# A change to a kernel

A Trainium2 kernel in raw Bass. Each change is traced through the code before it is run; then its result is given, and at the end why.

## The inputs

From the reference program:

~~~python
kernel_name = 'mk_adaln_ffn_d4_seqx_r8_df92a4'
~~~

The reference program's inputs, by name, type and shape:

~~~text
x: float32 [128, 32, 128]
cond_1024: float32 [128, 128]
L0_cond_W1: float32 [128, 128]
L0_cond_b1: float32 [128]
L0_cond_W2: float32 [128, 128]
L0_cond_b2: float32 [128]
L0_ffn_norm_scale: float32 [128]
L0_ffn_w_router: float32 [8, 128]
L0_ffn_w_up: float32 [8, 704, 128]
L0_ffn_w_down: float32 [8, 128, 352]
L1_cond_Wx: float32 [128, 512]
L1_cond_Wh: float32 [128, 512]
L1_cond_b: float32 [512]
L1_ffn_w_gate: float32 [384, 128]
L1_ffn_w_up: float32 [384, 128]
L1_ffn_w_down: float32 [128, 384]
L2_cond_weight: float32 [128, 128]
L2_ffn_rhs: float32 [128, 128]
L3_cond_W: float32 [128, 256]
L3_cond_b: float32 [128]
L3_cond_alpha: float32 [128]
L3_ffn_Wg: float32 [8, 128]
L3_ffn_W1: float32 [8, 128, 512]
L3_ffn_W2: float32 [8, 256, 128]
~~~

## The kernel

This version passes the check below. Parts that the changes do not touch are left out, as marked.

~~~python
from contextlib import ExitStack
import concourse.bass as bass
from concourse import mybir
F32 = mybir.dt.float32
F32R = mybir.dt.float32r
I32 = mybir.dt.int32
BF16 = mybir.dt.bfloat16
ALU = mybir.AluOpType
ACT = mybir.ActivationFunctionType
X = mybir.AxisListType.X
P = 128
S = 32
E = 8
BS = 4
NB = S // BS
N = BS * P
T = S * P
H0 = 352
H1 = 384
H3 = 256
CH0 = [(0, 128), (128, 128), (256, 96)]
CAP = int(T * 2 * 1.25 / E)
MAGIC = 1.5 * 2.0 ** 23
MAGIC16 = 192.0
Q16 = 32767.0
TINY = 1e-12
STEPS_OF = [8, 12, 12]
STEP0 = [0, 8, 20]
CHUNKS = len(STEPS_OF)
NT = [2 * n + 7 for n in STEPS_OF]
ROWS4 = [-(-n // 4) for n in NT]
TID0 = [4 * sum(ROWS4[:c]) for c in range(CHUNKS)]
GROUPS = [(c, TID0[c] + 4 * g, min(4, NT[c] - 4 * g)) for c in range(CHUNKS) for g in range(ROWS4[c])]
TILES = [(c, first + j, g, j) for g, (c, first, n) in enumerate(GROUPS) for j in range(n)]
NTT = len(TILES)
# ... lines 36 to 43 stand in the diff
    for _j in range(STEPS_OF[_c - 1]):
        SLOT_OF[STEP0[_c - 1] + _j] = CHUNK_TILE[_c] + 10 + 2 * _j
STEP_AT = {slot: step for step, slot in SLOT_OF.items()}
GROUP_AT = {n - 2: g for g, n in enumerate(FIRST_TILE)}
PART_AT = {SLOT_OF[s] - 2: p for p, (c, s, n) in enumerate(PARTS) if s in SLOT_OF}
COMBINE_AT = [(at - (2 if PARTS[p][2] == 4 and k == 0 else 1), p, k) for at, p in PART_AT.items() for k in range(2)]
TAIL = [s for s in range(S) if s not in SLOT_OF]
TAIL_PARTS = {s: p for p, (c, s, n) in enumerate(PARTS) if s not in SLOT_OF}
SLOTS = max(NTT, max(STEP_AT)) + 2
TURNED = []
for _n in range(-2, SLOTS):
    TURNED += [("g", GROUP_AT[_n])] if _n in GROUP_AT else []
    TURNED += [("x", PART_AT[_n])] if _n in PART_AT else []
TURNED += [("x", p) for p in TAIL_PARTS.values()]
TURN = {what: k for k, what in enumerate(TURNED)}
WCOL = 2176
DOWN0 = 4 * H0
STEPS3 = [16, 12, 4]
STEP03 = [0, 16, 28]
CHUNKS3 = len(STEPS3)
NT3 = [2 * n + 7 for n in STEPS3]
ROWS43 = [-(-n // 4) for n in NT3]
TID03 = [4 * sum(ROWS43[:c]) for c in range(CHUNKS3)]
GROUPS3 = [(c, TID03[c] + 4 * g, min(4, NT3[c] - 4 * g)) for c in range(CHUNKS3) for g in range(ROWS43[c])]
TILES3 = [(c, first + j, g, j) for g, (c, first, n) in enumerate(GROUPS3) for j in range(n)]
NTT3 = len(TILES3)
NSLOT3 = 4 * len(GROUPS3)
FIRST3 = [n for n, (c, t, g, j) in enumerate(TILES3) if j == 0]
CHUNK_TILE3 = [sum(NT3[:c]) for c in range(CHUNKS3 + 1)]
GROUP3_AT = {n - 2: g for g, n in enumerate(FIRST3)}
CHUNK3_OF = [c for c in range(CHUNKS3) for _ in range(STEPS3[c] // BS)]
QUAD3_AT = {CHUNK_TILE3[c + 1] + 12 + 8 * j: STEP03[c] // BS + j for c in range(CHUNKS3 - 1) for j in range(STEPS3[c] // BS)}
QUAD3_AT = {n: q for n, q in QUAD3_AT.items() if n < NTT3 + 3}
ROUTE_AT = {(STEP03[c] + STEPS3[c]) // BS + 2: c for c in range(CHUNKS3 - 1)}
MOST3 = max(STEPS3)
WCOL3 = 1536
DOWN3 = 4 * H3
GATHERS = [n for c, s, n in PARTS] + [BS] * NB
RING = 4
# ... lines 83 to 89 left out
CHUNK_OF = [c for c in range(CHUNKS) for _ in range(STEPS_OF[c] // BS)]
def columns(parts):
    at, out = 0, {}
# ... lines 93 to 98 left out
def gathers_through(i):
    return 32 * sum(GATHERS[j] for j in range(i % RING, i + 1, RING))
# ... lines 101 to 105 left out
def mixer_kernel(nc, x, params, consts, wx, bl, w_up, w_down, l1w, w1, w2, out):
    ctx = ExitStack()
    with ctx:
# ... lines 109 to 134 left out
        cnt = keep("cnt", [P, 7, E])
# ... lines 136 to 167 left out
        def gate_at(s, g, steps_in=1):
            first, second, both = ((GV[0], GV[1], GV[2]), (Z, TP, Y))[(s - TAIL[0]) // 2 % 2]
# ... lines 170 to 183 left out
        down_at = wall_e[:, :, DOWN0:].rearrange("p e (c z d) -> p e c z d", c=3, z=2)
        down_raw = raw_e[:, :, DOWN0:].rearrange("p e (c z d) -> p e c z d", c=3, z=2)
        xrows = [nc.dram_tensor(f"xrows{c}", (NT[c] * P, ROW), F32).ap() for c in range(CHUNKS)]
        yrows = [nc.dram_tensor(f"yrows{c}", (NT[c] * P, P), F32).ap() for c in range(CHUNKS)]
# ... lines 188 to 234 left out
        (zeros_set, idx_done, tids_done, turned, turned_hi, turned_lo,
         ht_mm, ht_hi_done, ht_lo_done, half_done, y_done, x1_done) = map(sem, [
             "zeros_set", "idx_done", "tids_done", "turned",
             "turned_hi", "turned_lo", "ht_mm", "ht_hi_done", "ht_lo_done", "half_done", "y_done", "x1_done"])
        scattered = [sem(f"scattered{c}") for c in range(CHUNKS)]
        gathered = [sem(f"gathered{r}") for r in range(RING)]
        xg_in = [sem(f"xg_in{r}") for r in range(3)]
        y_out = [sem(f"y_out{r}") for r in range(4)]
        scattered3 = scattered + [sem(f"scattered3{c}") for c in range(CHUNKS, CHUNKS3)]
# ... lines 244 to 251 left out
        wu_hi_done, wu_lo_done, wd_hi_done, wd_lo_done = map(
            sem, ["wu_hi_done", "wu_lo_done", "wd_hi_done", "wd_lo_done"])
# ... lines 254 to 305 left out
        def _(sp):
# ... lines 307 to 326 left out
            for c, (row, rows) in enumerate(CH0):
                sp.dma_start(down_raw[0:rows, :, c, 1, :],
                             w_down[:, row:row + rows, :].rearrange("e p d -> p e d")).then_inc(wdown_in, 16)
            for c in range(1, CHUNKS):
# ... lines 331 to 336 left out
            def load_rows(g):
                c, first, n = GROUPS[g]
                first -= TID0[c]
                sp.wait_ge(scattered[c], 32 * STEPS_OF[c])
# ... lines 341 to 365 left out
            def load_rows3(g):
                c, first, n = GROUPS3[g]
                r, first = (len(GROUPS) + g) % 3, first - TID03[c]
                sp.wait_ge(scattered3[c], 32 * (STEPS3[c] + (STEPS_OF[c] if c < CHUNKS else 0)))
# ... lines 370 to 394 left out
        def _(pe):
# ... lines 396 to 406 left out
            def score(k):
                pe.wait_ge(xn_done, k + 1)
                bank, first = SCORES[CHUNK_OF[k]], k * BS - STEP0[CHUNK_OF[k]]
# ... lines 410 to 413 left out
            def counted(c):
                pe.wait_ge(counts_done, c + 1)
                pe.matmul(COUNTS[c][:, 256:256 + E], cst("before"), cnt[:, c, :], start=True, stop=True)
                pe.matmul(COUNTS[c][:, 256 + E:256 + 2 * E], cst("ones"), cnt[:, c, :], start=True, stop=True).then_inc(before_mm, 1)
# ... lines 418 to 453 left out
            def turn_x1(p):
                c, s0, steps_in = PARTS[p]
                pe.wait_ge(x1_done, p + 1)
# ... lines 457 to 471 left out
                    pe.matmul(to, xg_lo[:, g % 2, at], weights(n, P, first, H0), start=False, stop=False)
                    pe.matmul(to, xg_hi[:, g % 2, at], weights(n, P, 2 * H0 + first, H0), start=False,
                              stop=True).then_inc(signal, 1)
            def turn_h0(n):
                pe.wait_ge(h0_done, n + 1)
                need(pe, ht_lo_done, n)
                for c in range(3):
                    last = pe.transpose(HT[:, c * P:(c + 1) * P], h0[:, n % 3, c * P:(c + 1) * P], ident)
                last.then_inc(ht_mm, 1)
            def down0(n):
                pe.wait_ge(ht_lo_done, n + 1)
                need(pe, y_done, n)
                y = Y[:, 0:2 * P]
                for c, (row, rows) in enumerate(CH0):
                    at = slice(c * P, (c + 1) * P)
                    low = (y[:, 0:P], hT_lo[0:rows, n % 2, at], weights(n, rows, DOWN0 + 2 * P * c, P))
                    if c == 2:
                        pe.matmul(*low, start=False, stop=False)
                    last = pe.matmul(y, hT_hi[0:rows, n % 2, at], weights(n, rows, DOWN0 + 2 * P * c, 2 * P),
                                     start=(c == 0), stop=(c == 2))
                    if c < 2:
                        pe.matmul(*low, start=False, stop=False)
                last.then_inc(down_mm, 1)
            def lstm_inputs(s):
                p = PART_OF[s]
                at = block_of(s - PARTS[p][1], P)
                if s == PARTS[p][1]:
                    pe.wait_ge(turned_lo, TURN["x", p] + 1)
                pe.wait_ge(gates_done, s + 1)
                pe.matmul(Z[:, :], ones_r[:], bl2[:], start=True, stop=False)
                product(Z[:, :], xs_hi[:, p % 2, at], xs_lo[:, p % 2, at], wx_hi[:], wx_lo[:],
                        start=False, stop=False)
            def lstm_state(s):
                pe.wait_ge(slot_done, s + 1)
                pe.matmul(Z[:, :], hT[:, block_of(s, P)], prm("Wh"), start=False, stop=True).then_inc(z_mm, 1)
            def turn_state(s):
                pe.wait_ge(state2_done, s + 1)
# ... lines 509 to 515 stand in the diff
                    up0(n)
                if n in STEP_AT:
                    lstm_state(STEP_AT[n])
                if n in GROUP_AT:
                    turn_rows_in(GROUP_AT[n])
                if n in PART_AT:
                    turn_x1(PART_AT[n])
                if 1 <= n <= NTT:
                    turn_h0(n - 1)
                if n == SLOT_OF[0] - 1:
                    pe.wait_ge(wx_lo_done, 2)
                    pe.wait_ge(wh_halved, 1)
                    pe.wait_ge(late_in, 16)
# ... lines 529 to 534 stand in the diff
                    turn_state(STEP_AT[n - 1])
            def keep_awake(products):
                for _ in range(products):
                    pe.matmul(GV[3][:, :], wx_hi[:, 0:P], wx_hi[:], start=True, stop=True)
            def gate_inputs(s):
                p = PART_OF[s]
                at = slice((s - PARTS[p][1]) * P, (s - PARTS[p][1] + 2) * P)
                if s == PARTS[p][1]:
                    pe.wait_ge(turned_lo, TURN["x", p] + 1)
                need(pe, gate_done, 4 * (s - TAIL[0] - 2))
                for g in GATES:
                    to, hi, lo = gate_at(s, g, 2), wx_hi[:, block_of(g, P)], wx_lo[:, block_of(g, P)]
                    pe.matmul(to, hi, xs_hi[:, p % 2, at], start=(g != 2), stop=False, skip_group_check=True)
                    pe.matmul(to, hi, xs_lo[:, p % 2, at], start=False, stop=False, skip_group_check=True)
                    pe.matmul(to, lo, xs_hi[:, p % 2, at], start=False, stop=False, skip_group_check=True)
            def gate_states(s):
                pe.wait_ge(slot_done, s + 1)
                for g in GATES:
                    m = pe.matmul(gate_at(s, g), prm("Wh")[:, block_of(g, P)], hT[:, block_of(s, P)], start=False,
                                  stop=(s % 2 == 1 and g != 3), skip_group_check=True)
                    if g != 3:
                        m.then_inc(zt_mm, 1)
            pe.wait_ge(cell_done, TAIL[0] + 1)
            pe.transpose(XT[:, 0:P], cell[:], ident).then_inc(h_turned, 1)
            keep_awake(36)
            turn_x1(TAIL_PARTS[TAIL[0]])
            gate_inputs(TAIL[0])
            for s in TAIL:
                gate_states(s)
                if s + 2 in TAIL_PARTS:
                    turn_x1(TAIL_PARTS[s + 2])
                if s % 2 == 1 and s < S - 1:
                    gate_inputs(s + 1)
                if s < S - 1:
                    keep_awake(2)
                else:
                    pe.wait_ge(l1q_done, 1)
                    for n in range(9):
# ... lines 573 to 627 left out
            def counted3(c):
                pe.wait_ge(counts_done, CHUNKS + c + 1)
# ... lines 630 to 745 left out
            for n in range(NTT3 + 3):
# ... lines 747 to 750 left out
                if n in QUAD3_AT:
                    turn_x3(QUAD3_AT[n], 1 + sum(m <= n for m in GROUP3_AT if m >= 0))
# ... lines 753 to 761 left out
        def _(act):
# ... lines 763 to 779 left out
            def root(c):
                at = slice(STEP0[c], STEP0[c] + STEPS_OF[c])
# ... lines 782 to 809 left out
            nc.scalar.copy(down_at[:, :, 0:2, 0, :], down_raw[:, :, 0:2, 1, :]).then_inc(wd_hi_done, 1)
            nc.scalar.copy(down_at[0:96, :, 2, 0, :], down_raw[0:96, :, 2, 1, :]).then_inc(wd_hi_done, 1)
# ... lines 812 to 829 left out
            def high_x1(p):
                c, s0, steps_in = PARTS[p]
# ... lines 832 to 834 left out
                if p and PARTS[p - 1][1] <= TAIL[0]:
                    act.wait_ge(z_mm, PARTS[p - 1][1])
                elif p:
                    act.wait_ge(zt_mm, 3 * (PARTS[p - 1][1] - 2 - TAIL[0]) + 1)
# ... lines 839 to 858 left out
            def cell_tanh(s):
                act.wait_ge(cell_done, s + 2)
                at = cell_t if s in TAIL else cell
# ... lines 862 to 882 left out
            def gate_tanh(s):
                for k, g in enumerate(GATES):
                    act.wait_ge(zt_mm, 3 * (s - TAIL[0]) + min(k, 2) + 1)
                    nc.scalar.activation(gact[:, g, :], gate_at(s, g), ACT.Tanh, scale=0.5,
                                         bias=prm("blT")[:, g:g + 1]).then_inc(gate_done, 1)
            high_x1(TAIL_PARTS[TAIL[0]])
            for s in TAIL:
                gate_tanh(s)
                cell_tanh(s)
                if s + 2 in TAIL_PARTS:
                    high_x1(TAIL_PARTS[s + 2])
# ... lines 894 to 996 left out
            def layer2(i, middle=True, tail=True, ahead=True):
# ... lines 998 to 1007 left out
                if ahead:
# ... lines 1009 to 1013 left out
                if ahead:
# ... lines 1015 to 1017 left out
                if ahead:
# ... lines 1019 to 1025 left out
                if ahead:
# ... lines 1027 to 1029 left out
                if ahead:
# ... lines 1031 to 1033 left out
                if ahead:
# ... lines 1035 to 1043 left out
            layer2(NB - 1, ahead=False)
            layer2(NB, ahead=False)
            layer2(NB + 1, middle=False, ahead=False)
# ... lines 1047 to 1067 left out
            for n in range(NTT3 + 3):
                if n < NTT3:
                    gelu(n)
                if n in GROUP3_AT:
                    high_rows3(GROUP3_AT[n])
                if 2 <= n < NTT3 + 2:
                    high_h3(n - 2)
                if n >= 3:
                    keep_y3(n - 3)
                if n == 12:
                    act.wait_ge(centred, 2)
                    nc.scalar.activation(rowst[:, 2, :], rowst[:, 2, :], ACT.Exp).then_inc(exp_done, 1)
        @block.vector
        def _(dve):
            dve.memset(col(EPS_RMS), 1e-6)
            dve.memset(col(MAG), MAGIC)
            dve.memset(col(NMAG), -MAGIC)
            dve.memset(col(EPS_L2), 1e-8).then_inc(eps_set, 1)
            dve.memset(zeros[:], 0.0).then_inc(zeros_set, 1)
            dve.memset(gact[0:33], 0.0).then_inc(bl_zeroed, 1)
            dve.memset(hrow[:, :, P:], 0.0)
            dve.memset(h0[:, :, H0:], 0.0)
            dve.memset(cell[:], 0.0).then_inc(cell_done, 1)
            dve.wait_ge(cell_done, 1)
            dve.wait_ge(params_in, 16)
            dve.wait_ge(cond_mm, 2)
            dve.tensor_tensor(gate1[:], GV[1][:, 0:P], prm("b2"), ALU.add).then_inc(gate_pre, 1)
            dve.wait_ge(cond_act, 2)
            link(dve, dve.tensor_scalar(gate1[:], gate1[:], 0.5, 1.5, ALU.mult, ALU.add))
            def gated(k):
                dve.wait_ge(x_in[k // 2], 16)
                at = slice(k * BS, (k + 1) * BS)
                dve.tensor_tensor(hrow[:, at, 0:P], tok[:, at, :], over(gate1[:], BS), ALU.mult).then_inc(h_done, 1)
            def summed(k):
                dve.wait_ge(square_done, k + 1)
                dve.tensor_reduce(rowst[:, 3, k * BS:(k + 1) * BS], square[:, k % 2].rearrange("p (s d) -> p s d", s=BS),
                                  X, ALU.add).then_inc(sum_done, 1)
            def low_up(e):
# ... lines 1106 to 1116 stand in the diff
                mask_e, count_e = (ap.rearrange("p (s e) -> p s e", e=E) for ap in (mask, count))
                link(dve, dve.tensor_tensor(mask_e, part, wide(top, E), ALU.is_equal))
                link(dve, dve.tensor_tensor_scan(count, of8, mask, 0.0, ALU.mult, ALU.add))
                link(dve, dve.scalar_tensor_tensor(out=first, in0=count_e, scalar=1.0, in1=mask_e, op0=ALU.is_equal, op1=ALU.mult))
                link(dve, dve.scalar_tensor_tensor(out=part, in0=first, scalar=-3.0e38, in1=part, op0=ALU.mult, op1=ALU.add))
                link(dve, dve.tensor_reduce(runner, part, X, ALU.max))
                link(dve, dve.tensor_tensor(mask_e, part, wide(runner, E), ALU.is_equal))
                link(dve, dve.tensor_tensor_scan(count, of8, mask, 0.0, ALU.mult, ALU.add))
                link(dve, dve.scalar_tensor_tensor(out=second, in0=count_e, scalar=1.0, in1=mask_e, op0=ALU.is_equal, op1=ALU.mult))
                link(dve, dve.tensor_tensor(sel.rearrange("p (e s) -> p s e", e=E), first, second, ALU.add))
                link(dve, dve.tensor_tensor_scan(flat(place), of_n, sel, 0.0, ALU.mult, ALU.add))
            def slots(n, tiles, before_at, through, base, ceiled, slot, picked, place, pos, slot_index):
                link(dve, dve.tensor_scalar(ceiled, ceiled, MAGIC, MAGIC, ALU.add, ALU.subtract))
                link(dve, dve.tensor_tensor_scan(through, cst("of8")[:, 0:E], ceiled, 0.0, ALU.mult, ALU.add))
                link(dve, dve.tensor_tensor(base, through, ceiled, ALU.subtract))
                link(dve, dve.scalar_tensor_tensor(out=base, in0=base, scalar=float(P), in1=before_at, op0=ALU.mult, op1=ALU.add))
                link(dve, dve.tensor_scalar(base, base, 1.0, None, ALU.subtract))
                slot_e = slot[:, 0:n * E].rearrange("p (s e) -> p s e", e=E)
                link(dve, dve.tensor_tensor(slot_e.rearrange("p s e -> p e s"), place, wide(base, n), ALU.add))
                scratch = [flat(wsel[:])[:, 128 * k:128 * k + n * E].rearrange("p (s e) -> p s e", e=E) for k in range(2)]
                for k in range(2):
                    last = dve.tensor_tensor(scratch[k], picked[:, k], slot_e, ALU.mult)
                link(dve, last)
                for k in range(2):
                    last = dve.tensor_reduce(pos[:, k], scratch[k], X, ALU.add)
                link(dve, last)
                return dve.tensor_copy(slot_index, pos)
            def experts(tiles, through, over_at, tile_f, width, to):
                grid_at = over_at[:, 0:tiles * E].rearrange("p (t e) -> p t e", e=E)
                link(dve, dve.tensor_tensor(grid_at, cst("tile_no")[0:1, 0:tiles].unsqueeze(2).broadcast_to([1, tiles, E]),
                                            through[0:1].unsqueeze(1).broadcast_to([1, tiles, E]), ALU.is_ge))
                link(dve, dve.tensor_reduce(tile_f[:, 0:tiles], grid_at, X, ALU.add))
                link(dve, dve.tensor_scalar(tile_f[:, 0:tiles], tile_f[:, 0:tiles], float(E - 1), float(width), ALU.min, ALU.mult))
                return dve.tensor_copy(to, tile_f[:, 0:tiles])
            def flat(ap):
                return ap.rearrange("p s e -> p (s e)")
            def place_of(c):
                return place0[:, STEP0[c] * E:(STEP0[c] + STEPS_OF[c]) * E].rearrange("p (e s) -> p e s", e=E)
            def pick(c):
                n, at = STEPS_OF[c], slice(STEP0[c], STEP0[c] + STEPS_OF[c])
                part, top, runner = scores[:, at], rowst[:, 0, at], rowst[:, 1, at]
                dve.wait_ge(sqrt_done, c + 1)
                link(dve, dve.reciprocal(hrow[:, at, P], rowst[:, 3, at]))
                dve.wait_ge(score_mm, at.stop // BS)
                link(dve, dve.tensor_tensor(part, SCORES[c][:, 0:n * E].rearrange("p (s e) -> p s e", e=E),
                                            hrow[:, at, P].unsqueeze(2).broadcast_to([P, n, E]), ALU.mult))
                link(dve, dve.tensor_reduce(top, part, X, ALU.max))
                dve.tensor_tensor(expo[:, at], part, wide(top, E), ALU.subtract)
                choose(n, part, pick0[:, 0, at], pick0[:, 1, at], top, runner, sel0[:, 0:n * E], place_of(c))
                dve.tensor_copy(cnt[:, c, :], place_of(c)[:, :, n - 1]).then_inc(counts_done, 1)
# ... lines 1167 to 1173 stand in the diff
                dve.tensor_copy(before_at, COUNTS[c][:, 256:256 + E])
# ... lines 1175 to 1180 stand in the diff
            gated(1)
            summed(0)
            gated(2)
            summed(1)
            gated(3)
            summed(2)
# ... lines 1187 to 1193 stand in the diff
            summed(5)
            gated(7)
            summed(6)
            summed(7)
# ... lines 1198 to 1208 stand in the diff
            def weigh():
                dve.wait_ge(exp_done, 1)
                link(dve, dve.tensor_reduce(cw[:, 1, :], expo[:], X, ALU.add))
                link(dve, dve.reciprocal(cw[:, 0, :], cw[:, 1, :]))
                link(dve, dve.tensor_tensor(cw[:, 1, :], cw[:, 0, :], rowst[:, 2, :], ALU.mult))
            def lstm_parts():
                dve.wait_ge(late_in, 16)
                dve.tensor_scalar(prm("blT")[:, 0:3], prm("blT")[:, 0:3], 0.5, None, ALU.mult)
                dve.tensor_scalar(prm("Wh")[:, 0:3 * P], prm("Wh")[:, 0:3 * P], 0.5, None, ALU.mult).then_inc(wh_halved, 1)
                dve.wait_ge(wx_in, 48)
                dve.tensor_scalar(xacc[:, 3 * P:], xacc[:, 3 * P:], 2.0, None, ALU.mult).then_inc(wx_scaled, 1)
                dve.tensor_scalar(gact[0:33, 3, :], gact[0:33, 3, :], 2.0, None, ALU.mult).then_inc(wx_scaled, 1)
            def low_lstm():
                dve.wait_ge(wx_hi_done, 2)
                dve.tensor_tensor(wx_lo[:], xacc[:], wx_hi[:].bitcast(F32), ALU.subtract).then_inc(wx_lo_done, 1)
                dve.tensor_tensor(bl2[32:33], gact[32:33].rearrange("p g d -> p (g d)"), bl2[32:33].bitcast(F32),
                                  ALU.subtract).then_inc(wx_lo_done, 1)
            def low_rows(g):
                n = GROUPS[g][2] * P
                dve.wait_ge(turned_hi, TURN["g", g] + 1)
                dve.scalar_tensor_tensor(out=xg_lo[:, g % 2, 0:n], in0=XT[:, 0:n], scalar=prm("nscale"),
                                         in1=xg_hi[:, g % 2, 0:n].bitcast(F32), op0=ALU.mult,
                                         op1=ALU.subtract).then_inc(turned_lo, 1)
            def low_x1(p):
                at = slice(0, PARTS[p][2] * P)
                dve.wait_ge(turned_hi, TURN["x", p] + 1)
                dve.tensor_tensor(xs_lo[:, p % 2, at], XT[:, at], xs_hi[:, p % 2, at].bitcast(F32),
                                  ALU.subtract).then_inc(turned_lo, 1)
            def hidden0(n):
                dve.wait_ge(v_mm, n + 1)
                dve.wait_ge(silu_done, n + 1)
                need(dve, ht_mm, n - 2)
                dve.scalar_tensor_tensor(out=h0[:, n % 3, 0:H0], in0=GV[2 * (n % 2) + 1][:, 0:H0],
                                         scalar=xg[:, TILES[n][2] % 3, TILES[n][3], P:P + 1], in1=silu0[:, n % 2, :],
                                         op0=ALU.mult, op1=ALU.mult).then_inc(h0_done, 1)
            def low_h0(n):
                dve.wait_ge(ht_hi_done, n + 1)
                dve.tensor_tensor(hT_lo[:, n % 2, :], HT[:, 0:3 * P], hT_hi[:, n % 2, :].bitcast(F32),
                                  ALU.subtract).then_inc(ht_lo_done, 1)
            def add_y(n):
                dve.wait_ge(half_done, n + 1)
                dve.tensor_tensor(ysb[:, n % 4, :], ysb[:, n % 4, :], Y[:, P:2 * P], ALU.add).then_inc(y_done, 1)
            def combine(p, k):
                c, s0, steps_in = PARTS[p]
                if k == 0:
                    if p == 0:
                        dve.wait_ge(r_done, NB)
                    dve.wait_ge(gathered[p % RING], gathers_through(p))
                for s in range(s0, s0 + steps_in):
                    last = dve.scalar_tensor_tensor(out=tok[:, s, :], in0=yg[:, k, s - STEP0[c], :],
                                                    scalar=cw[:, k, s:s + 1], in1=tok[:, s, :], op0=ALU.mult,
                                                    op1=ALU.add)
                if k == 0:
                    link(dve, last)
                else:
                    last.then_inc(x1_done, 1)
            def state_parts(s):
                dve.wait_ge(gates_done, s + 2)
                dve.wait_ge(cell_done, s + 1)
                dve.scalar_tensor_tensor(out=uv[:, 0, :], in0=gact[:, 0, :], scalar=1.0, in1=gact[:, 3, :],
                                         op0=ALU.add, op1=ALU.mult).then_inc(uv_done, 1)
                dve.scalar_tensor_tensor(out=uv[:, 1, :], in0=gact[:, 1, :], scalar=1.0, in1=cell[:],
                                         op0=ALU.add, op1=ALU.mult).then_inc(uv_done, 1)
                dve.wait_ge(uv_done, 2 * s + 2)
                dve.scalar_tensor_tensor(out=cell[:], in0=uv[:, 1, :], scalar=0.5, in1=uv[:, 0, :],
                                         op0=ALU.mult, op1=ALU.add).then_inc(cell_done, 1)
            def state(s):
                dve.wait_ge(tcell_done, s + 1)
                dve.scalar_tensor_tensor(out=state2[:], in0=gact[:, 2, :], scalar=1.0, in1=tcell[:],
                                         op0=ALU.add, op1=ALU.mult).then_inc(state2_done, 1)
            def keep_state(s):
                dve.wait_ge(h_turned, s + 1)
                dve.tensor_copy(hT[:, block_of(s + 1, P)], turned_state(s)).then_inc(slot_done, 1)
                if s % BS == BS - 1:
                    dve.wait_ge(slot_done, s + 2)
                    dve.tensor_reduce(maxima[:, block_of(s // BS, 1)], hT[:, (s - 3) * P + P:(s + 1) * P + P], X, ALU.max,
# ... lines 1285 to 1292 stand in the diff
                    lstm_parts()
                if n == 22:
                    low_lstm()
                if n < NTT:
                    hidden0(n)
                if n in GROUP_AT:
                    low_rows(GROUP_AT[n])
                if n in PART_AT:
                    low_x1(PART_AT[n])
                if n - 1 in STEP_AT:
                    state(STEP_AT[n - 1])
                if 1 <= n <= NTT:
                    low_h0(n - 1)
                if n in STEP_AT:
                    state_parts(STEP_AT[n])
                if n - 1 in STEP_AT:
                    keep_state(STEP_AT[n - 1])
                if 2 <= n < NTT + 2:
                    add_y(n - 2)
                if 6 <= n < 6 + NB:
                    add_h(n - 6)
                for at, p, k in COMBINE_AT:
                    if at == n:
# ... lines 1316 to 1326 stand in the diff
                                         op0=ALU.add, op1=ALU.mult).then_inc(uv_done, 1)
                dve.wait_ge(gate_done, 4 * k + 3)
                dve.scalar_tensor_tensor(out=uv[:, 0, :], in0=gact[:, 0, :], scalar=1.0, in1=gact[:, 3, :],
                                         op0=ALU.add, op1=ALU.mult).then_inc(uv_done, 1)
                dve.wait_ge(uv_done, 2 * s + 2)
                dve.scalar_tensor_tensor(out=cell_t[:], in0=uv[:, 1, :], scalar=0.5, in1=uv[:, 0, :],
                                         op0=ALU.mult, op1=ALU.add).then_inc(cell_done, 1)
                dve.wait_ge(tcell_done, s + 1)
                dve.scalar_tensor_tensor(out=hT[:, block_of(s + 1, P)], in0=gact[:, 2, :], scalar=1.0, in1=tcell[:],
                                         op0=ALU.add, op1=ALU.mult).then_inc(slot_done, 1)
                if s % BS == BS - 1:
                    dve.wait_ge(slot_done, s + 2)
                    dve.tensor_reduce(maxima[:, block_of(s // BS, 1)], hT[:, (s - 3) * P + P:(s + 1) * P + P], X, ALU.max,
                                      apply_absolute_value=True).then_inc(part_max, 1)
                if s + 2 in TAIL_PARTS:
                    low_x1(TAIL_PARTS[s + 2])
            dve.wait_ge(h_turned, TAIL[0] + 1)
            link(dve, dve.tensor_copy(cell_t[:], XT[:, 0:P]))
            combine(TAIL_PARTS[TAIL[0]], 0)
            combine(TAIL_PARTS[TAIL[0]], 1)
            low_x1(TAIL_PARTS[TAIL[0]])
            for s in TAIL[:-BS]:
                step_t(s)
            raw = l1_raw.rearrange("p (g k) -> p g k", k=32)
            qv = l1_q.rearrange("p (g k) -> p g k", k=32)
            dve.wait_ge(l1w_in, 16)
            link(dve, dve.tensor_reduce(wscale[:, 0, :], raw, X, ALU.max, apply_absolute_value=True))
            link(dve, dve.tensor_scalar(wscale[:, 0, :], wscale[:, 0, :], 1.0 / 7.0, TINY, ALU.mult, ALU.max))
            link(dve, dve.reciprocal(wscale[:, 1, :], wscale[:, 0, :]))
            for j in range(BS):
                step_t(TAIL[-BS + j])
                if j == 0:
                    link(dve, dve.tensor_tensor(qv, raw, wide(wscale[:, 1, :], 32), ALU.mult))
                    link(dve, dve.tensor_scalar(l1_q, l1_q, MAGIC, MAGIC, ALU.add, ALU.subtract))
                if j == 1:
                    dve.tensor_tensor(qv, qv, wide(wscale[:, 0, :], 32), ALU.mult).then_inc(l1q_done, 1)
                if j == 2:
                    link(dve, dve.tensor_scalar(ysT[:], prm("condT"), P ** -0.5, None, ALU.mult))
                    link(dve, dve.tensor_tensor(f1[:, 0, :], ysT[:], ysT[:], ALU.mult))
                    link(dve, dve.tensor_tensor(f1[:, 1, :], prm("l2w"), prm("l2w"), ALU.mult))
            for b in range(3):
                dve.wait_ge(l1_hi_done, b + 1)
                at = slice(4 * b, min(4 * b + 4, 9))
                dve.tensor_tensor(l1_lo[:, at, :].rearrange("p n d -> p (n d)"), GV[b][:, 0:min(4, 9 - 4 * b) * P],
                                  l1_hi[:, at, :].rearrange("p n d -> p (n d)").bitcast(F32),
                                  ALU.subtract).then_inc(l1_lo_done, 1)
# ... lines 1373 to 1387 left out
            def parts_of_x(i, b):
# ... lines 1389 to 1391 left out
                dve.tensor_scalar(xq_hi[:, b, :], hT[:, at], MAGIC, None, ALU.subtract).then_inc(xq_hi_done, 1)
                dve.wait_ge(xq_hi_done, i + 1)
                dve.scalar_tensor_tensor(out=xq_lo[:, b, :], in0=hT[:, at], scalar=MAGIC,
                                         in1=xq_hi[:, b, :].bitcast(F32), op0=ALU.subtract,
                                         op1=ALU.subtract).then_inc(xq_lo_done, 1)
# ... lines 1397 to 1401 left out
            def block_b(i, b, ahead=True):
                maximum_of(i, 0, up_s)
                if ahead:
# ... lines 1405 to 1412 left out
            dve.tensor_scalar(f1[:, 2, :], f1[:, 2, :], MAGIC, None, ALU.subtract).then_inc(prep_in, 1)
# ... lines 1414 to 1417 left out
            block_b(NB - 2, 0, ahead=False)
            block_b(NB - 1, 1, ahead=False)
# ... lines 1420 to 1438 left out
            def gated_sig(i, b, ahead=True):
                at = gate_s[:, block_of(i, 3 * N)]
                dve.wait_ge(sig_rounded, i + 1)
                dve.scalar_tensor_tensor(out=at, in0=sig_s[:, b, :], scalar=MAGIC16, in1=at,
                                         op0=ALU.subtract, op1=ALU.mult).then_inc(gs_done, 1)
                if ahead:
# ... lines 1445 to 1453 left out
            gated_sig(NB - 1, 1, ahead=False)
# ... lines 1455 to 1461 left out
            def outer(i):
# ... lines 1463 to 1465 left out
                dve.scalar_tensor_tensor(out=at, in0=ups, scalar=MAGIC, in1=at, op0=ALU.subtract,
# ... lines 1467 to 1497 left out
            def low_o(i, c):
                dve.wait_ge(oq_hi_done, 3 * i + c + 1)
                dve.scalar_tensor_tensor(out=oq_lo[:, c, :], in0=o_int[:, c * N:(c + 1) * N], scalar=MAGIC,
                                         in1=oq_hi[:, c, :].bitcast(F32), op0=ALU.subtract,
                                         op1=ALU.subtract).then_inc(oq_lo_done, 1)
# ... lines 1503 to 1537 left out
            def give_slots(c):
                n, at = STEPS3[c], slice(STEP03[c], STEP03[c] + STEPS3[c])
                total, earlier, through, base = (cnt3[:, k, :] for k in (4, 5, 6, 7))
                dve.wait_ge(before_mm, CHUNKS + c + 1)
# ... lines 1542 to 1547 left out
                slots(n, NT3[c], cnt3[:, 8, :], through, base, total, slot3, pick3[:, :, at], place3[c], pos3[:, :, at],
                      idx[:, :, at]).then_inc(idx3_done, 1)
                experts(4 * ROWS43[c], through, tiles3, tile3_f, WCOL3,
                        tids3[:, TID03[c]:TID03[c] + 4 * ROWS43[c]]).then_inc(tids3_done, 1)
                if c == CHUNKS3 - 1:
                    dve.tensor_tensor(rowst[:, 2, :], rowst[:, 1, :], rowst[:, 0, :], ALU.subtract).then_inc(centred, 1)
            def layer2(i, main=True, middle=True, tail=True, ahead=True):
# ... lines 1555 to 1565 left out
                if ahead:
# ... lines 1567 to 1575 left out
                if ahead:
# ... lines 1577 to 1584 left out
            layer2(NB - 1, ahead=False)
            layer2(NB, main=False, ahead=False)
            layer2(NB + 1, main=False, middle=False, ahead=False)
            def low_rows3(g):
                n = GROUPS3[g][2] * P
                dve.wait_ge(turned3_hi, g + 1)
                dve.tensor_tensor(xg3_lo[:, g % 2, 0:n], XT[:, 0:n], xg3_hi[:, g % 2, 0:n].bitcast(F32),
                                  ALU.subtract).then_inc(turned3_lo, 1)
# ... lines 1593 to 1597 left out
            def low_h3(n):
                dve.wait_ge(ht3_hi_done, n + 1)
                dve.tensor_tensor(hT3_lo[:, n % 2, :], HT3[n % 2][:, 0:H3], hT3_hi[:, n % 2, :].bitcast(F32),
                                  ALU.subtract).then_inc(ht3_lo_done, 1)
# ... lines 1602 to 1605 left out
            def combine3(q):
                dve.wait_ge(gathered[(len(PARTS) + q) % RING], gathers_through(len(PARTS) + q))
# ... lines 1608 to 1637 left out
                        last = dve.tensor_tensor(chosen[:, at, :], chosen[:, at, :],
                                                 place3[c].rearrange("p e s -> p s e"), ALU.mult)
                    link(dve, last)
                    link(dve, dve.tensor_reduce(pos3[:, k, :], chosen, X, ALU.add))
                link(dve, dve.scalar_tensor_tensor(out=cw[:], in0=pos3, scalar=float(CAP), in1=cw[:], op0=ALU.is_le, op1=ALU.mult))
            low_rows3(0)
            for n in range(NTT3 + 3):
                if n < NTT3:
                    hidden3(n)
                if n in GROUP3_AT:
                    low_rows3(GROUP3_AT[n])
                if 2 <= n < NTT3 + 2:
                    low_h3(n - 2)
                if n >= 3:
                    add_y3(n - 3)
                if n == 4:
                    pick_steps(CHUNKS3 - 1)
                if n == 8:
                    give_slots(CHUNKS3 - 1)
                if n == 14:
                    final_weights()
                if n in QUAD3_AT:
                    combine3(QUAD3_AT[n])
            for q in range(len(QUAD3_AT), NB):
                combine3(q)
        @block.gpsimd
        def _(pool):
            pool.wait_ge(rows_zeroed[0], 16 * -(-NT[0] * ROW // ZEROS))
            pool.wait_ge(idx_done, 1)
            def scatter(c, first, last):
                for s in range(first, last):
                    for k in range(2):
                        nc.gpsimd.indirect_dma_start(out=xrows[c], out_offset=bass.IndirectOffsetOnAxis(ap=idx[:, k, s:s + 1], axis=0),
                                                     in_=hrow[:, s, :], in_offset=None).then_inc(scattered[c], 16)
            def gather(p):
                c, s0, steps_in = PARTS[p]
                if s0 == STEP0[c]:
                    for r in range(4):
                        pool.wait_ge(y_out[r], 16 * len(range(r, CHUNK_TILE[c + 1], 4)))
                    if c:
                        pool.wait_ge(x1_done, p)
                for s in range(s0, s0 + steps_in):
                    for k in range(2):
                        nc.gpsimd.indirect_dma_start(out=yg[:, k, s - STEP0[c], :], out_offset=None, in_=yrows[c],
                                                     in_offset=bass.IndirectOffsetOnAxis(ap=idx[:, k, s:s + 1], axis=0)
                                                     ).then_inc(gathered[p % RING], 16)
            scatter(0, 0, 8)
            pool.wait_ge(rows_zeroed[1], 16 * sum(-(-NT[c] * ROW // ZEROS) for c in range(1, CHUNKS)))
            pool.wait_ge(idx_done, 2)
            scatter(1, 8, 20)
            pool.wait_ge(idx_done, 3)
            scatter(2, 20, 32)
            pool.wait_ge(r_done, NB)
            for c in range(CHUNKS):
                pool.wait_ge(scattered[c], 32 * STEPS_OF[c])
            for p in range(len(PARTS)):
                gather(p)
            def scatter3(c):
                pool.wait_ge(idx3_done, c + 1)
                pool.wait_ge(hsrow_done, (STEP03[c] + STEPS3[c]) // BS)
                for s in range(STEP03[c], STEP03[c] + STEPS3[c]):
                    for k in range(2):
                        nc.gpsimd.indirect_dma_start(out=xrows3[c], out_offset=bass.IndirectOffsetOnAxis(ap=idx[:, k, s:s + 1], axis=0),
                                                     in_=hsrow[:, s, :], in_offset=None).then_inc(scattered3[c], 16)
            def gather3(q):
                c, r = CHUNK3_OF[q], (len(PARTS) + q) % RING
                if q * BS == STEP03[c]:
                    for t in range(4):
                        pool.wait_ge(y_out[t], 16 * len(range(t, NTT + CHUNK_TILE3[c + 1], 4)))
                if q >= 4:
                    pool.wait_ge(orow_done, q - 3)
                for j in range(BS):
                    for k in range(2):
                        s = q * BS + j
                        nc.gpsimd.indirect_dma_start(out=yg3[q % 4][:, k, j, :], out_offset=None, in_=yrows3[c],
                                                     in_offset=bass.IndirectOffsetOnAxis(ap=idx[:, k, s:s + 1], axis=0)
                                                     ).then_inc(gathered[r], 16)
            for e in range(E):
                pool.wait_ge(w1_hi_done, e + 1)
                nc.gpsimd.tensor_tensor(up3_lo[:, e, :], up3_raw[:, e, :], up3_hi[:, e, :].bitcast(F32),
                                        ALU.subtract).then_inc(w1_lo_done, 1)
            pool.wait_ge(w2_hi_done, 1)
            nc.gpsimd.tensor_tensor(down3_at[:, :, :, 1, :], down3_raw[:, :, :, 1, :],
                                    down3_at[:, :, :, 0, :].bitcast(F32), ALU.subtract).then_inc(w2_lo_done, 1)
# ... lines 1722 to 1724 left out
            for c in range(CHUNKS3):
                pool.wait_ge(scattered3[c], 32 * (STEPS3[c] + (STEPS_OF[c] if c < CHUNKS else 0)))
# ... lines 1727 to 1771 left out
~~~

## The check

Each version is built for the chip and then run in the instruction-level simulator with its race detector on. The run must end, and the outputs must be finite and agree with the reference within bounds. A version can fail by a data race, a semaphore race, a deadlock, NaN or inf, wrong values, a read of memory that it has not written, or a refusal by the build. The simulator fills memory that was never written with NaN and refuses most reads of bytes that still belong to an earlier tile.

## Change 1, to the kernel above

~~~diff
--- before.py
+++ after.py
@@ -36,8 +36,8 @@
 NSLOT = 4 * len(GROUPS)
 FIRST_TILE = [n for n, (c, t, g, j) in enumerate(TILES) if j == 0]
 CHUNK_TILE = [sum(NT[:c]) for c in range(CHUNKS + 1)]
-PARTS = [(c, STEP0[c] + at, n) for c in range(CHUNKS)
-         for at, n in [(0, 2), (2, 2)] + [(at, 4) for at in range(4, STEPS_OF[c], 4)]]
+SPLIT = [[2, 2, 4], [2, 2, 4, 4], [2, 2, 2, 2, 4]]
+PARTS = [(c, STEP0[c] + sum(SPLIT[c][:k]), n) for c in range(CHUNKS) for k, n in enumerate(SPLIT[c])]
 PART_OF = [p for p, (c, s0, n) in enumerate(PARTS) for _ in range(n)]
 SLOT_OF = {}
 for _c in range(1, CHUNKS):
@@ -509,7 +509,6 @@
                 pe.transpose(turned_state(s), state2[:], ident).then_inc(h_turned, 1)
             turn_rows_in(0)
             pe.wait_ge(wu_lo_done, E)
-            pe.wait_ge(wd_lo_done, 3)
             pe.wait_ge(tids_done, 2)
             for n in range(SLOTS):
                 if n < NTT:
@@ -529,6 +528,8 @@
                     pe.wait_ge(tids_done, CHUNKS)
                 if n + 1 in STEP_AT:
                     lstm_inputs(STEP_AT[n + 1])
+                if n == 2:
+                    pe.wait_ge(wd_lo_done, 3)
                 if 2 <= n < NTT + 2:
                     down0(n - 2)
                 if n - 1 in STEP_AT:
@@ -1106,11 +1107,10 @@
                 dve.wait_ge(wu_hi_done, e + 1)
                 dve.tensor_tensor(up_lo[:, e, :], up_raw[:, e, :], up_hi[:, e, :].bitcast(F32),
                                   ALU.subtract).then_inc(wu_lo_done, 1)
-            def low_down():
+            def low_down(c):
                 dve.wait_ge(wd_hi_done, 2)
-                for c in range(3):
-                    dve.tensor_tensor(down_at[0:CH0[c][1], :, c, 1, :], down_raw[0:CH0[c][1], :, c, 1, :],
-                                      down_at[0:CH0[c][1], :, c, 0, :].bitcast(F32), ALU.subtract).then_inc(wd_lo_done, 1)
+                dve.tensor_tensor(down_at[0:CH0[c][1], :, c, 1, :], down_raw[0:CH0[c][1], :, c, 1, :],
+                                  down_at[0:CH0[c][1], :, c, 0, :].bitcast(F32), ALU.subtract).then_inc(wd_lo_done, 1)
             def choose(n, part, first, second, top, runner, sel, place):
                 mask, count = flat(wsel[:])[:, 0:n * E], flat(wsel[:])[:, 128:128 + n * E]
                 of8, of_n = cst("of8")[:, 0:n * E], cst(f"of{n}")[:, 0:n * E]
@@ -1167,7 +1167,7 @@
                 last = dve.tensor_tensor(rowst[:, 2, at], runner, top, ALU.subtract)
                 if c == CHUNKS - 1:
                     last.then_inc(centred, 1)
-            def give(c):
+            def give_rows(c):
                 n, at = STEPS_OF[c], slice(STEP0[c], STEP0[c] + STEPS_OF[c])
                 ceiled, through, base, before_at = (cnt[:, k, :] for k in (3, 4, 5, 6))
                 dve.wait_ge(before_mm, c + 1)
@@ -1175,6 +1175,8 @@
                 link(dve, dve.tensor_scalar(ceiled, COUNTS[c][:, 256 + E:256 + 2 * E], 1.0 / P, 0.5 - 0.5 / P, ALU.mult, ALU.add))
                 slots(n, NT[c], before_at, through, base, ceiled, slot0, pick0[:, :, at], place_of(c), cw[:, :, at],
                       idx[:, :, at]).then_inc(idx_done, 1)
+            def give_tiles(c):
+                through = cnt[:, 4, :]
                 experts(4 * ROWS4[c], through, tiles0[:, 0:256], tiles0[:, 256:288], WCOL,
                         tids[:, TID0[c]:TID0[c] + 4 * ROWS4[c]]).then_inc(tids_done, 1)
             gated(0)
@@ -1187,7 +1189,8 @@
             summed(3)
             pick(0)
             gated(4)
-            give(0)
+            give_rows(0)
+            give_tiles(0)
             gated(5)
             summed(4)
             gated(6)
@@ -1198,11 +1201,11 @@
             pick(1)
             for e in range(4):
                 low_up(e)
-            give(1)
+            give_rows(1)
+            give_tiles(1)
             pick(2)
             for e in range(4, E):
                 low_up(e)
-            low_down()
             def add_h(k):
                 rows = tok[:, k * BS:(k + 1) * BS, :]
                 dve.tensor_tensor(rows, rows, hrow[:, k * BS:(k + 1) * BS, 0:P], ALU.add).then_inc(r_done, 1)
@@ -1285,8 +1288,12 @@
                                       apply_absolute_value=True).then_inc(part_max, 1)
             low_rows(0)
             for n in range(SLOTS):
+                if n < 3:
+                    low_down(n)
                 if n == 4:
-                    give(2)
+                    give_rows(2)
+                if n == 5:
+                    give_tiles(2)
                 if n == 12:
                     weigh()
                 if n == 19:
@@ -1316,11 +1323,11 @@
                         combine(p, k)
             def step_t(s):
                 k = s - TAIL[0]
-                for ahead, halves in ((3, (0,)), (2, (1,))):
-                    if s + ahead in TAIL_PARTS and s + ahead > TAIL[0] + 2:
-                        combine(TAIL_PARTS[s + ahead], halves[0])
-                if s == TAIL[0]:
-                    combine(TAIL_PARTS[s + 2], 0)
+                if s + 3 in TAIL_PARTS and PARTS[TAIL_PARTS[s + 3]][2] == 4:
+                    combine(TAIL_PARTS[s + 3], 0)
+                if s + 2 in TAIL_PARTS:
+                    if PARTS[TAIL_PARTS[s + 2]][2] == 2:
+                        combine(TAIL_PARTS[s + 2], 0)
                     combine(TAIL_PARTS[s + 2], 1)
                 dve.wait_ge(gate_done, 4 * k + 1)
                 dve.scalar_tensor_tensor(out=uv[:, 1, :], in0=gact[:, 1, :], scalar=1.0, in1=cell_t[:],
~~~

### Trace

1. The hunks in order.
   - PARTS is built from SPLIT. This feeds PART_OF, PART_AT, COMBINE_AT, TAIL_PARTS, TURN, GATHERS, and through them `gathered[...]`, `xs_hi`/`xs_lo`, `x1_done`.
   - PE: `pe.wait_ge(wd_lo_done, 3)` is removed before the slot loop.
   - PE: the same wait is added at n == 2, before `down0`.
   - DVE: `low_down` takes one c.
   - DVE: `give` becomes `give_rows` and `give_tiles`; `through` is re-taken as `cnt[:, 4, :]`.
   - DVE: calls for chunks 0 and 1 are adjacent pairs; `low_down()` leaves the preamble.
   - DVE: `low_down(n)` runs at slots 0 to 2, `give_rows(2)` at 4, `give_tiles(2)` at 5.
   - DVE: the combine schedule in `step_t` changes.

2. Constants. NT = [23, 31, 31], CHUNK_TILE = [0, 23, 54, 85]. SLOT_OF puts steps 0..7 at slots 33..47 and steps 8..19 at 64..86, so TAIL = 20..31. The old PARTS had 11 entries, with chunk 2 as (20,2), (22,2), (24,4), (28,4). The new one has 12: parts 0..6 are unchanged, then 7=(20,2), 8=(22,2), 9=(24,2), 10=(26,2), 11=(28,4). TAIL_PARTS = {20:7, 22:8, 24:9, 26:10, 28:11}. Slot-phase tables keep their values.

3. Does moving the wd_lo_done wait let `down0` read unwritten weights, or close a cycle? The only printed PE reader of the DOWN0 columns is `down0(n - 2)`, first called at n = 2, directly after the new wait. DVE issues `low_down(0)`, `(1)`, `(2)` at the head of slots 0, 1, 2, each incrementing by 1, so 3 is reached. Before `low_down(2)` DVE needs v_mm 2 and the ht_hi_done for tile 0; these come from PE work at slots 0 and 1, before PE's new wait. PE's `turn_h0(1)` in slot 2 needs h0_done 2, given by `hidden0(1)` in DVE slot 1. No cycle. Each call also keeps `dve.wait_ge(wd_hi_done, 2)`, so ACT's high halves are complete first.

4. Does splitting `give` lose bytes? `through` is row 4 of cnt both in `give_rows` and in `give_tiles`. `slots` writes it with `link` around the scan. Between slots 4 and 5 the printed DVE calls write h0, xg_lo, hT_lo, ysb; none writes cnt. `counted` and `pick` for chunk 2 precede the loop. Chunk 2's tids are needed for tiles from 54, behind `pe.wait_ge(tids_done, CHUNKS)`. The placement of tiles0 is in left-out lines, so an alias cannot be judged; nothing printed shows one.

5. Do the two-deep xs buffers survive the shorter parts? `high_x1(p)` waits by part p-1's start. p = 8: PARTS[7][1] = 20 gives z_mm ≥ 20, so part 6 is used up. p = 9: zt_mm ≥ 3*(22-2-20)+1 = 1, the first `gate_states(20)` product, issued after `gate_inputs(20)` read part 7. p = 10: 3*2+1 = 7, in `gate_states(22)`, after `gate_inputs(22)` read part 8. p = 11: 13, after `gate_inputs(24)` read part 9. The Trainium skill's TensorE page states that matmuls start and complete in program order, so these counts cover the earlier reads. `low_x1` writes xs_lo only behind turned_hi, which follows those ACT writes.

6. Does the tail combine each part once and in order? Before the loop: combine(7, 0) and (7, 1). s = 20: part 8, both halves. s = 22: part 9, both. s = 24: part 10, both. s = 25: s+3 = 28 has size 4, so combine(11, 0). s = 26: combine(11, 1). x1_done thus rises to 8, 9, 10, 11, 12. PE calls `turn_x1` after `gate_states(20)`, `(22)`, `(24)`, `(26)`; each waits p+1. DVE's combine precedes its waits on that step's gate_done, and needs only gathers. Order is consistent and no cycle appears.

7. Does the gather ring still separate in-flight parts? `RING = 4`, increments go to `gathered[p % RING]`. In `gather`, waits stand only under `if s0 == STEP0[c]`: y_out, and `pool.wait_ge(x1_done, p)` for c > 0. Run it:
   - chunk 0: parts 0, 1, 2 on semaphores 0, 1, 2.
   - chunk 1: part 3 waits x1_done ≥ 3; parts 3, 4, 5, 6 on 3, 0, 1, 2. Four parts, four semaphores.
   - chunk 2: part 7 waits x1_done ≥ 7; parts 7, 8, 9, 10 on 3, 0, 1, 2, and then part 11 on 11 % 4 = 3.

   Part 11 shares semaphore 3 with part 7, and Pool reaches it with no wait after the one at part 7. In the old layout the chunk's last part was 10, so the ring was not reused inside a chunk.

8. The waits on semaphore 3. gathers_through(7) = 32*(GATHERS[3] + GATHERS[7]) = 32*(2+2) = 128. Part 3 leaves 64. Part 7 contributes 2 steps * 2 halves * 16 = 64. Part 11 contributes 4*2*16 = 128 to the same semaphore, ending at 256 = gathers_through(11). DVE's combine(7, 0) waits for 128. Could something order part 11's gathers after that wait? x1_done ≥ 7 is met by part 6's combine, before part 7 is combined; x1_done ≥ 8 is asked nowhere in `gather`. `PARTS[7..11]` go out back to back. So part 11's increments can help meet the wait meant for part 7.

9. Does queue order save it? Both parts' DMAs issue from Pool. The Trainium skill's DMA page says the 16 engines finish independently, each posting its own +1, and that two DMAs in flight sharing one semaphore can pass a wait before the earlier one has fully landed. An engine that is ahead can post for part 11 while a slower one still owes part 7. The order is therefore not guaranteed, and the threshold 128 has two sets of increments that can meet it.

10. The later ring users: gather3 now starts at (12+0) % 4 = 0, and combine3 uses the same len(PARTS) expression with gathers_through, so counts agree. The y_out waits and chunk order put these after the tail's gathers.

11. Weighing. The moved weight wait, the split give, the xs buffers and the combine order all close on printed lines. The ring does not: five parts of chunk 2 are issued on four semaphores, with parts 7 and 11 both on gathered[3] and nothing between. This holds structurally, whatever the simulated timing, so the race detector should report a wait that different increments can meet. Stale rows of yg, a data race in the same place, would be a consequence of it. The forecast is a semaphore race on gathered[3].

Verdict before the run: it fails with a semaphore race (chance of passing: 4 in 100).

### Result

The version failed with a semaphore race.

~~~text
SemaphoreRace: DVE (I-14722) waits for semaphore $139 gathered3 >= 128, which can be met by Pool (I-16802) (incremented it to 80), Pool (I-16805) (incremented it to 96), Pool (I-16808) (incremented it to 112), Pool (I-16811) (incremented it to 128) and also by Pool (I-16808) (incremented it to 112), Pool (I-16811) (incremented it to 128), Pool (I-16850) (incremented it to 144), Pool (I-16853) (incremented it to 160): on hardware the wait may pass after either.
~~~

## Trying a fix

Steps 7 and 8 found it: `combine(7, 0)` waits for gathered3 >= 128; the message's 80 to 128 are part 7's four gathers, its 144 and 160 part 11's. `SPLIT`'s twelfth part set it off. Pool must wait for part 7's combine; this needs no semaphore beyond `x1_done`.

~~~diff
--- before.py
+++ after.py
@@ -1684,4 +1684,6 @@
                     if c:
                         pool.wait_ge(x1_done, p)
+                elif p >= RING:
+                    pool.wait_ge(x1_done, p - RING + 1)
                 for s in range(s0, s0 + steps_in):
                     for k in range(2):
~~~

Part 11 now waits for `x1_done` >= 8, which `combine(7, 1)` raises after DVE's wait for 128, so its increments come after that wait. Parts 4 to 6 and 8 to 10 ask only counts already met. DVE reaches `combine(7, 1)` without part 11's rows, so no printed cycle appears. The remaining risk is a fault hidden so far, such as an alias of `tiles0` in left-out lines; it weighs little. Chance of passing: 88 in 100.

The patched version passed the check.

The run confirms that the added wait removes the semaphore race, and it showed no second fault; the patched version was not run on a chip. The words "Pool must wait for part 7's combine" are stricter than needed: a wait in Pool for gathered3 >= 128 before part 11 would also put part 11's increments after the counted ones. It cures the fault: part 11's gathers follow part 7's combine. Their overlap with that combine is given up, while all of change 1 stays. `elif p >= RING` also reaches parts 4 to 6 and 8 to 10, with waits already met. No other printed place needs mending.

## Why change 1 failed

The rule is that increments which a wait does not count, but which can stand in for those it counts, must be ordered after that wait, or after the increments it does count. The message shows it broken, and the DMA page of the Trainium skill gives the reason: with two DMAs in flight on one semaphore, the later one's increments can fill the count before the earlier one has landed. Before the change, chunk 2 had four parts, so `gather` reused a semaphore only across a chunk-start wait. That page reports stale data on trn2 from such sharing, so a chip could combine stale `yg` rows; this kernel was not run there.

The trace in hindsight. The forecast was right, by the true cause; steps 7 to 9 decided it.

One slip, in step 4: it lists "h0, xg_lo, hT_lo, ysb" as written between slots 4 and 5. `GROUP_AT` is first tile minus 2, which starts -2, 2, 6, so `low_rows` does not run at slot 4 or 5 and xg_lo is not written there. The conclusion about cnt stands.

Step 4 also rests on left-out lines for where `counted(2)` is called and where tiles0 lies. The patched version keeps the split `give`, the moved weight wait and the combine order, and it passed, so those doubts close for the simulator.

To carry over. When a change cuts work into more parts over a fixed ring of DMA semaphores, count the parts issued between two waits that guard reuse. If that count exceeds the ring, look for an order that puts the later user's increments after the wait on the earlier user, or after the increments which that wait counts.
